# A change to a kernel

A Trainium2 kernel in Tile. Each change is traced through the code before it is run; then its result is given, and at the end why.

## The inputs

From the reference program:

~~~python
kernel_name = 'mk_hybrid_d1_jaxref_r8_6d8276'
~~~

The reference program's inputs, by name, type and shape:

~~~text
L0_attn_a_x: float32 [4, 1024, 256]
L0_attn_a_W_rvk: float32 [768, 256]
L0_attn_a_W_out: float32 [256, 256]
L0_attn_a_time_decay: float32 [256]
L0_attn_a_time_first: float32 [256]
L0_attn_b_wq: float32 [256, 256]
L0_attn_b_bq: float32 [256]
L0_attn_b_wk: float32 [256, 256]
L0_attn_b_bk: float32 [256]
L0_attn_b_wv: float32 [256, 256]
L0_attn_b_bv: float32 [256]
L0_attn_b_wg: float32 [256, 256]
L0_attn_b_bg: float32 [256]
L0_attn_b_wo: float32 [256, 256]
L0_attn_b_bo: float32 [256]
L0_attn_b_gn_w: float32 [256]
L0_attn_b_gn_b: float32 [256]
L0_attn_b_gamma: float32 [16]
L0_ffn_router_w: float32 [256, 64]
L0_ffn_router_bias: float32 [64]
L0_ffn_wg: float32 [64, 256, 64]
L0_ffn_wu: float32 [64, 256, 64]
L0_ffn_wd: float32 [64, 64, 256]
L0_ffn_swg: float32 [2, 256, 256]
L0_ffn_swu: float32 [2, 256, 256]
L0_ffn_swd: float32 [2, 256, 256]
~~~

## The kernel

This version passes the check below. Parts that the changes do not touch are left out, as marked.

~~~python
from contextlib import ExitStack
import numpy as np
import concourse.bass as bass
import concourse.tile as tile
from concourse import mybir
from concourse._compat import with_exitstack
from concourse.masks import make_identity
F32 = mybir.dt.float32
BF16 = mybir.dt.bfloat16
I32 = mybir.dt.int32
U32 = mybir.dt.uint32
AF = mybir.ActivationFunctionType
ALU = mybir.AluOpType
AX = mybir.AxisListType
# ... lines 15 to 17 left out
P = 128
D = 256
KC = D // P
SEG = 512
TT = SEG // P
E = 64
F = 64
TOPK = 4
EPS = 1e-5
H = 16
# ... lines 28 to 33 stand in the diff
    shape = list(a.shape)
    shape[axis] = n
    return a.to_broadcast(shape)
def track(steps, lo, hi):
    return [(lo + (hi - lo) * n / len(steps), step) for n, step in enumerate(steps)]
def merge(*tracks):
    for _, step in sorted((s for t in tracks for s in t), key=lambda s: s[0]):
        step()
@with_exitstack
def hybrid_kernel(ctx: ExitStack, tc: tile.TileContext, a: dict, out: bass.AP):
    nc = tc.nc
    B, T, _ = a["x"].shape
    N = B * T
    NSEG = N // SEG
    SPB = T // SEG
    NS = a["swd"].shape[0] // P
    NPAGE = (N * TOPK + E * (P - 1)) // P
    NPAIR = (NPAGE + 1) // 2
    def seg_dram(t, i):
        b, s = divmod(i, SPB)
        return t[b, s * SEG : (s + 1) * SEG, :].rearrange("(t p) d -> p t d", p=P)
    const = ctx.enter_context(tc.tile_pool(name="const", bufs=1))
    dram = ctx.enter_context(tc.tile_pool(name="dram", bufs=1, space=DRAM))
    psum = ctx.enter_context(tc.tile_pool(name="psum", bufs=3, space=PSUM))
    def bank(tag, name, shape=None):
        return psum.tile(shape or [P, SEG], F32, tag=tag, bufs=2 if tag == "C" else 3, name=name)
    ident = const.tile([P, P], F32, name="ident")
    make_identity(nc, ident)
    eps_t = const.tile([P, 1], F32, name="eps_t")
    nc.vector.memset(eps_t, EPS)
    xs = [const.tile([P, TT, D], F32, name=f"x{i}") for i in range(NSEG)]
    nc.sync.dma_start(out=xs[0], in_=seg_dram(a["x"], 0))
    ones = const.tile([P, P], BF16, name="ones")
    nc.vector.memset(ones, 1.0)
    upper = const.tile([P, P], BF16, name="upper")
    nc.gpsimd.affine_select(
        out=upper, in_=ones, compare_op=ALU.is_ge, fill=0.0, base=-1,
        pattern=[[1, P]], channel_multiplier=-1,
    )
    experts_i = const.tile([P, E], I32, name="experts_i")
    nc.gpsimd.iota(experts_i, pattern=[[1, E]], base=0, channel_multiplier=0)
    experts = const.tile([P, E], F32, name="experts")
# ... lines 76 to 81 stand in the diff
    nc.vector.tensor_copy(out=pages, in_=pages_i)
    wr_sb = const.tile([P, KC, E], F32, name="wr_sb")
    rbias = const.tile([P, E], F32, name="rbias")
    WD = KC * 2 * F
    wx = dram.tile([E, P, WD + P], F32, name="wx")
    sent = dram.tile([NPAIR * P, 2, D], F32, name="sent")
    made = dram.tile([NPAIR * P, 2, D], F32, name="made")
    rows_sent = sent.rearrange("r j d -> (r j) d")
# ... lines 90 to 95 stand in the diff
    def load_router():
        nc.sync.dma_start(out=wr_sb, in_=a["router_w"].rearrange("(k p) f -> p k f", p=P))
        nc.sync.dma_start(out=rbias, in_=a["router_bias"].partition_broadcast(P))
    def load_shared(what):
        got = []
        for n, w in enumerate(("swg", "swu", "swd")):
            t = wide(n, f"{what}{w}").rearrange("p (k f) -> p k f", f=a[w].shape[1])
            nc.sync.dma_start(out=t, in_=a[w].rearrange("(k p) f -> p k f", p=P))
            got.append(t)
        return got
    def clear_pages(zeros, lo, hi):
        nc.sync.dma_start(
            out=sent[lo * P : hi * P].rearrange("(c p) j d -> p c (j d)", p=P),
            in_=bc(zeros, 1, hi - lo),
        )
    def lay_out_experts():
        for k in range(KC):
            for j, w in enumerate((a["wg"], a["wu"])):
                c = (k * 2 + j) * F
                nc.sync.dma_start(
                    out=wx[:, :, c : c + F],
                    in_=w[k * P : (k + 1) * P, :].rearrange("p (e f) -> e p f", f=F),
                )
        for h in range(2):
            nc.sync.dma_start(
                out=wx[:, h * F : (h + 1) * F, WD:],
                in_=a["wd"][:, h * P : (h + 1) * P].rearrange("(e f) d -> e f d", f=F),
# ... lines 123 to 129 stand in the diff
            st = pool.tile([P, 6], F32, tag="ln_st", name=f"st_{i}_{t}")
            nc.vector.bn_stats(out=st, in_=xt)
            nc.vector.bn_aggr(out=mv[:, t, :], in_=st)
# ... lines 133 to 144 stand in the diff
        for k in range(KC):
            tp = bank("B", f"tp_{i}_{k}", [P, n * P])
            for t in range(n):
                nc.tensor.transpose(
                    tp[:, t * P : (t + 1) * P], xn[:, t, k * P : (k + 1) * P], ident
                )
            nc.any.tensor_copy(out=xnT[:, k, :], in_=tp)
    class Ffn:
# ... lines 153 to 160 stand in the diff
            def norm():
                st["xn"] = layernorm(pool, [xs[i][:, t, :] for t in range(TT)], nm)
                self.xnT[i] = self.turned(i)
                transposed(st["xn"], TT, self.xnT[i], nm)
            def logits():
                xnT = self.xnT[i]
                lp = bank("B", f"lp_{nm}", [P, TT, E])
                for t in range(TT):
                    for k in range(KC):
                        nc.tensor.matmul(
                            lp[:, t, :], lhsT=xnT[:, k, t * P : (t + 1) * P], rhs=wr_sb[:, k, :],
                            start=(k == 0), stop=(k == KC - 1),
                        )
                lg = pool.tile([P, TT, E], F32, tag="lg", name=f"lg_{nm}")
                nc.scalar.copy(out=lg, in_=lp)
                st["lg"] = lg
            def pick():
                lg = st["lg"]
                sel = pool.tile([P, TT, E], F32, tag="sel", name=f"sel_{nm}")
                nc.vector.tensor_add(out=sel, in0=lg, in1=bc(rbias, 1, TT))
                m8 = pool.tile([P, TT, 8], F32, tag="m8", name=f"m8_{nm}")
                ix = pool.tile([P, TT, 8], U32, tag="ix", name=f"ix_{nm}")
                for t in range(TT):
                    nc.vector.max(out=m8[:, t, :], in_=sel[:, t, :])
                    nc.vector.max_index(out=ix[:, t, :], in_max=m8[:, t, :], in_values=sel[:, t, :])
                ixf = pool.tile([P, TT, TOPK], F32, tag="ixf", name=f"ixf_{nm}")
                nc.vector.tensor_copy(out=ixf, in_=ix[:, :, :TOPK])
                oh = pool.tile([P, TT, TOPK, E], BF16, tag="oh", bufs=1, name=f"oh_{nm}")
                nc.vector.tensor_tensor(
                    out=oh.rearrange("p t k e -> p (t k) e"), in0=bc(experts, 1, TT * TOPK),
                    in1=bc(ixf.rearrange("p t k -> p (t k)"), 2, E), op=ALU.is_equal,
                )
# ... lines 193 to 264 stand in the diff
                nc.vector.tensor_mul(out=tmp, in0=oh, in1=bc(v, 2, TOPK))
                got = self.keep.tile([P, TT * TOPK], F32, tag=what, name=f"{what}_{nm}")
                nc.vector.tensor_reduce(
                    out=got, in_=tmp.rearrange("p t k e -> p (t k) e"), axis=AX.X, op=ALU.add
                )
                return got
            def weigh():
                row = of_picked(st["oh"], st["pos"], "row")
                to, sl, pg = (
                    self.keep.tile([P, TT * TOPK], U32, tag=n, bufs=b, name=f"{n}_{nm}")
                    for n, b in (("to", None), ("to_sl", 2), ("to_pg", 2))
                )
                nc.vector.tensor_copy(out=to, in_=row)
                nc.vector.tensor_scalar(
                    out=sl, in0=to, scalar1=P - 1, scalar2=1,
                    op0=ALU.bitwise_and, op1=ALU.logical_shift_left,
                )
                nc.vector.tensor_scalar(
                    out=pg, in0=to, scalar1=P.bit_length() - 1, scalar2=1,
                    op0=ALU.logical_shift_right, op1=ALU.bitwise_and,
                )
                nc.vector.tensor_scalar(
                    out=to, in0=to, scalar1=P.bit_length(), scalar2=P.bit_length(),
                    op0=ALU.logical_shift_right, op1=ALU.logical_shift_left,
                )
                nc.vector.tensor_tensor(out=to, in0=to, in1=sl, op=ALU.bitwise_or)
                nc.vector.tensor_tensor(out=to, in0=to, in1=pg, op=ALU.bitwise_or)
                st["to"] = to
                w = of_picked(st["oh"], st["lg"], "w")
                wv = w.rearrange("p (t k) -> p t k", k=TOPK)
                mx = pool.tile([P, TT], F32, tag="mx", name=f"mx_{nm}")
                nc.vector.tensor_reduce(out=mx, in_=wv, axis=AX.X, op=ALU.max)
                nc.vector.tensor_sub(out=wv, in0=wv, in1=bc(mx, 2, TOPK))
                nc.scalar.activation(out=w, in_=w, func=AF.Exp)
                sm = pool.tile([P, TT], F32, tag="sm", name=f"sm_{nm}")
                nc.vector.tensor_reduce(out=sm, in_=wv, axis=AX.X, op=ALU.add)
                nc.vector.reciprocal(out=sm, in_=sm)
                nc.vector.tensor_mul(out=wv, in0=wv, in1=bc(sm, 2, TOPK))
                self.pick[i] = dict(to=to, w=w)
            def send(t):
                for k in range(TOPK):
                    c = t * TOPK + k
                    ins = nc.gpsimd.indirect_dma_start(
                        out=rows_sent[: pairs_until(i) * 2 * P, :],
                        out_offset=bass.IndirectOffsetOnAxis(ap=st["to"][:, c : c + 1], axis=0),
                        in_=st["xn"][:, t, :], in_offset=None,
                    )
                    group = f"sends_{self.name}"
                    tc.declare_no_dep(
# ... lines 314 to 320 stand in the diff
            def up(c):
                if c == 0:
                    st["h"] = self.pool.tile([P, NS, SEG], F32, tag="sh", bufs=1, name=f"sh_{nm}")
                s = slice(c * P, (c + 1) * P)
                g, u = bank("A", f"g_{nm}_{c}"), bank("A", f"u_{nm}_{c}")
                for ps, w in ((g, self.weights[0]), (u, self.weights[1])):
                    for k in range(KC):
                        nc.tensor.matmul(
                            ps, lhsT=w[:, k, s], rhs=self.xnT[i][:, k, :],
                            start=(k == 0), stop=(k == KC - 1),
                        )
                h = st["h"][:, c, :]
                nc.scalar.activation(out=h, in_=g, func=AF.Silu)
                nc.vector.tensor_mul(out=h, in0=u, in1=h)
            def down(q):
                o = bank("C", f"o_{nm}_{q}", [P, 2, D])
                for t in range(2):
                    s = slice((2 * q + t) * P, (2 * q + t + 1) * P)
                    for c in range(NS):
                        nc.tensor.matmul(
                            o[:, t, :], lhsT=st["h"][:, c, s], rhs=self.weights[2][:, c, :],
                            start=(c == 0), stop=(c == NS - 1),
                        )
                xt = xs[i][:, 2 * q : 2 * q + 2, :]
                nc.vector.tensor_add(out=xt, in0=o, in1=xt)
            return [lambda c=c: up(c) for c in range(NS)] + [
# ... lines 347 to 354 stand in the diff
                nm = f"{self.name}{p}"
                _, got = nc.values_load_multi_w_load_instructions(
                    self.owner[p : p + 1, :], engines=[SP], min_val=0, max_val=E - 1,
                    skip_runtime_bounds_check_because="place() counts at most E - 1 experts",
                )
                x = pool.tile([P, 2, D], F32, tag="rx", bufs=4, name=f"rx_{nm}")
                w = pool.tile([P, 4, D], F32, tag="R4", bufs=4, name=f"rw_{nm}")
                w = w.rearrange("p a d -> p (a d)")[:, : 2 * (WD + P)].rearrange("p (j c) -> p j c", j=2)
                nc.sync.dma_start(out=x, in_=sent[p * P : (p + 1) * P])
                for j, e in enumerate(got):
# ... lines 365 to 367 left out
                st[p] = dict(x=x, w=w)
            def up(p):
                nm, s = f"{self.name}{p}", st[p]
                tp = bank("B", f"rt_{nm}", [P, KC, 2, P])
# ... lines 372 to 376 left out
                xT = pool.tile([P, KC, 2, P], F32, tag="rxT", bufs=2, name=f"rxT_{nm}")
                nc.vector.tensor_copy(out=xT, in_=tp)
                s["xT"] = xT
            def mid(p):
                nm, s = f"{self.name}{p}", st[p]
                gu = bank("A", f"rg_{nm}", [P, 2, P])
# ... lines 383 to 388 left out
                act = pool.tile([P, 2, P], F32, tag="rs", bufs=2, name=f"rs_{nm}")
                nc.scalar.activation(out=act[F:], in_=gu[:F], func=AF.Silu)
                h = pool.tile([P, 2, P], F32, tag="rh", bufs=2, name=f"rh_{nm}")
# ... lines 392 to 394 left out
            def down(p):
                nm, s = f"{self.name}{p}", st.pop(p)
                y = pool.tile([P, 2, D], F32, tag="ry", bufs=2, name=f"ry_{nm}")
                for c in range(2):
                    r = slice(c * F, (c + 1) * F)
                    yp = bank("B", f"rp_{nm}_{c}", [P, 2, P])
# ... lines 401 to 408 left out
            def step(p):
                if p < NPAIR:
                    load(p)
                for d, f in ((2, up), (3, mid), (4, down)):
                    if 0 <= p - d < NPAIR:
                        f(p - d)
# ... lines 415 to 420 stand in the diff
                for k in range(TOPK):
# ... lines 422 to 428 stand in the diff
            def add(t):
                for k in range(TOPK):
                    c = t * TOPK + k
                    nc.vector.scalar_tensor_tensor(
                        out=xs[i][:, t, :], in0=got[t][:, k, :], scalar=s["w"][:, c : c + 1],
                        in1=xs[i][:, t, :], op0=ALU.mult, op1=ALU.add,
# ... lines 435 to 446 stand in the diff
        rvk = pa.tile([P, KC, 3 * D], F32, name="rvk")
        wout = pa.tile([P, KC, D], F32, name="wout")
        w_t = pa.tile([P, KC], F32, name="w_t")
        u_t = pa.tile([P, KC], F32, name="u_t")
        nc.sync.dma_start(out=rvk, in_=a["W_rvk"].rearrange("(k p) d -> p k d", p=P))
        nc.sync.dma_start(out=w_t, in_=a["time_decay"])
        nc.sync.dma_start(out=u_t, in_=a["time_first"])
        nc.sync.dma_start(out=wout, in_=a["W_out"].rearrange("(k p) d -> p k d", p=P))
        load_router()
        ffn.weights = load_shared("f1_")
        nc.sync.dma_start(out=xs[1], in_=seg_dram(a["x"], 1))
        zeros = pa.tile([P, 2 * D], F32, name="zeros")
        nc.vector.memset(zeros, 0.0)
        done = 0
        for i in range(NSEG):
            if i > 1:
# ... lines 463 to 479 stand in the diff
                        ps, lhsT=rvk[:, k, lo : lo + P], rhs=st["xnT"][:, k, :],
# ... lines 481 to 549 stand in the diff
                op = bank("B", f"op_{i}_{h}", [P, 2, D])
                for t in range(2):
                    c0 = (2 * h + t) * P
                    for hf in range(KC):
                        nc.tensor.matmul(
                            op[:, t, :], lhsT=st[f"y{hf}"][:, c0 : c0 + P], rhs=wout[:, hf, :],
                            start=(hf == 0), stop=(hf == KC - 1),
# ... lines 557 to 566 stand in the diff
        nc.vector.memset(pw16[:, :Z], 0.0)
        nc.vector.memset(pw16[:, Z : Z + 1], 1.0)
        nc.vector.tensor_copy(out=pw16[:, Z + 1 : Z + 2], in_=g16)
        n = 1
        while n < CH:
            nc.vector.tensor_scalar_mul(
                out=pw16[:, Z + n + 1 : Z + 2 * n + 1], in0=pw16[:, Z + 1 : Z + n + 1],
                scalar1=pw16[:, Z + n : Z + n + 1],
            )
# ... lines 576 to 585 stand in the diff
        pw = ctx.enter_context(tc.tile_pool(name="pw", bufs=2))
        NQ = T // QS
        CPQ = QS // CH
        two = [wide(n, f"b_w{n}").rearrange("p (n k d) -> p n k d", n=2, d=D) for n in range(3)]
        wq, wk, wv, wg, wo = (two[n // 2][:, n % 2] for n in range(5))
        for n, t in (("wq", wq), ("wk", wk), ("wv", wv), ("wg_b", wg), ("wo", wo)):
# ... lines 592 to 595 left out
        bv_bc = pb.tile([P, D], F32, name="bv_bc")
        bo_bc = pb.tile([P, D], F32, name="bo_bc")
# ... lines 598 to 615 left out
        nc.gpsimd.affine_select(
            out=hmask, in_=hmask, compare_op=ALU.is_ge, fill=0.0, base=0,
            pattern=[[-HD, HPB]], channel_multiplier=1,
        )
        nc.gpsimd.affine_select(
            out=hmask, in_=hmask, compare_op=ALU.is_ge, fill=0.0, base=HD - 1,
# ... lines 622 to 624 left out
        nc.vector.tensor_scalar_mul(out=hmean, in0=bc(hmask, 2, HD), scalar1=1.0 / HD)
# ... lines 626 to 628 left out
        def normed(b, s, what):
            xnT = pw.tile([P, KC, QS], F32, tag="xnTb", bufs=1, name=f"xnT_{what}{b}_{s}")
            tiles = [xtile(b, s * CPQ + t) for t in range(CPQ)]
            xn = layernorm(pw, tiles, f"{what}{b}_{s}")
            transposed(xn, CPQ, xnT, f"{what}{b}_{s}")
            return xnT
        def project_T(dst, w, xnT, func, bias, name):
            for m in range(KC):
                ps = bank("B", f"{name}_{m}", [P, QS])
                for k in range(KC):
                    nc.tensor.matmul(
                        ps, lhsT=w[:, k, m * P : (m + 1) * P], rhs=xnT[:, k, :],
# ... lines 641 to 645 left out
        def batch(b):
# ... lines 647 to 649 left out
            def enter(j):
                s, jj = divmod(j, CPQ)
                nm = f"{b}_{j}"
                if jj == 0:
                    xnT = normed(b, s, "b")
# ... lines 655 to 663 left out
                xnT, qT, kT = seg["xnT"], seg["qT"][:, :, c], seg["kT"][:, :, c]
# ... lines 665 to 687 left out
                new = pw.tile([P, KC, P], F32, tag="S", name=f"S_{nm}")
# ... lines 689 to 755 left out
            def stats():
                values(*state["before"])
                FM = 512
                mv = pw.tile([P, KC, 2], F32, tag="gmv", name=f"gmv_{b}")
                for k in range(KC):
                    st = pw.tile([P, T // FM, 6], F32, tag="gst", name=f"gst_{b}_{k}")
# ... lines 762 to 767 left out
                scale = pw.tile([P, KC], F32, tag="gscale", name=f"gscale_{b}")
# ... lines 769 to 776 left out
                nc.scalar.activation(out=scale, in_=vp, func=AF.Sqrt, bias=eps_t)
                nc.vector.reciprocal(out=scale, in_=scale)
                nc.vector.tensor_mul(out=scale, in0=scale, in1=cols["gn_w"])
                state.update(mean=mean, scale=scale)
            def output(s):
                mean, scale = state["mean"], state["scale"]
                c = slice(s * QS, (s + 1) * QS)
                for k in range(KC):
                    nc.vector.tensor_scalar(
                        out=retT[:, k, c], in0=retT[:, k, c], scalar1=mean[:, k : k + 1],
                        scalar2=scale[:, k : k + 1], op0=ALU.subtract, op1=ALU.mult,
                    )
                    nc.vector.scalar_tensor_tensor(
                        out=gT[:, k, c], in0=retT[:, k, c], scalar=cols["gn_b"][:, k : k + 1],
                        in1=gT[:, k, c], op0=ALU.add, op1=ALU.mult,
                    )
                for t in range(s * CPQ, (s + 1) * CPQ):
                    op = bank("C", f"op_{b}_{t}", [P, D])
                    for k in range(KC):
                        nc.tensor.matmul(
                            op, lhsT=gT[:, k, t * P : (t + 1) * P], rhs=wo[:, k, :],
                            start=(k == 0), stop=(k == KC - 1),
                        )
                    xt = xtile(b, t)
                    nc.gpsimd.tensor_add(out=xt, in0=xt, in1=bo_bc)
                    nc.vector.tensor_add(out=xt, in0=op, in1=xt)
            return (
                [lambda j=j, g=g: part(j, g) for j in range(T // CH) for g in range(H // 4)]
                + [stats]
                + [lambda s=s: output(s) for s in range(NQ)]
            )
        return batch
    keep = ctx.enter_context(tc.tile_pool(name="keep", bufs=NSEG))
    pf = ctx.enter_context(tc.tile_pool(name="pf", bufs=2))
    pg = ctx.enter_context(tc.tile_pool(name="pg", bufs=2))
    f1 = Ffn("f1_", pf, keep)
    f2 = Ffn("f2_", pf, keep)
    def right(name):
        return tc.tile_pool(name=name, bufs=2, side="right", reuse_waits="tile")
    LAST = NSEG - 1
# ... lines 817 to 826 stand in the diff
                at = FIRST + b * BATCH
                batches += track(batch(b), at, at + BATCH)
            steps, gathers = track(f1.routed(pr), 0, NPAIR + 4), f1.gathers(pg)
            end = NPAIR + 4
            merge(
                steps,
                track(f1.shared(LAST), 0.5, 30),
                *([s for s in t if s[0] < end] for t in gathers),
                [s for s in batches if s[0] < end],
            )
        with right("turned") as pt:
            f2.turned = lambda i: pt.tile([P, KC, SEG], F32, tag="xnT", bufs=NSEG, name=f"xnT_f2_{i}")
# ... lines 839 to 845 stand in the diff
                *routes,
            )
# ... lines 848 to 854 stand in the diff
                for i in range(SPB, NSEG):
                    side += f2.shared(i)
                gathers = f2.gathers(pg)
                for i in range(NSEG):
                    store = lambda i=i: nc.sync.dma_start(out=seg_dram(out, i), in_=xs[i])
                    gathers.append([(max(gathers[2 * i + 1][-1][0], NPAIR) + 0.1, store)])
                merge(track(f2.routed(pr), 0, NPAIR + 4), track(side, 0.5, NPAIR), *gathers)
def _columns(v):
    return np.ascontiguousarray(v.reshape(-1, P).T)
def _layout(i):
    A, Bn, F = "L0_attn_a_", "L0_attn_b_", "L0_ffn_"
    def flat(w):
        return np.ascontiguousarray(w.transpose(1, 0, 2).reshape(w.shape[1], -1))
    return {
        "x": i[A + "x"],
        "W_rvk": np.ascontiguousarray(i[A + "W_rvk"].T),
        "W_out": np.ascontiguousarray(i[A + "W_out"].T),
        "time_decay": _columns(i[A + "time_decay"]),
        "time_first": _columns(i[A + "time_first"]),
# ... lines 874 to 890 left out
        "wd": i[F + "wd"].reshape(-1, D),
# ... lines 892 to 895 left out
def kernel(**inputs):
# ... lines 897 to 906 left out
    shape = inputs["L0_attn_a_x"].shape
# ... lines 908 to 912 left out
~~~

## The check

Each version is built for the chip and then run in the instruction-level simulator with its race detector on. The run must end, and the outputs must be finite and agree with the reference within bounds. A version can fail by a data race, a semaphore race, a deadlock, NaN or inf, wrong values, a read of memory that it has not written, or a refusal by the build. The simulator fills memory that was never written with NaN and refuses most reads of bytes that still belong to an earlier tile. Tile gives a tile its slot at its first write; tiles of one tag take their slots in the order in which the code first writes them, while other ready work may be reordered; a deadlock over slots is found when the kernel is built.

## Change 1, to the kernel above

~~~diff
--- before.py
+++ after.py
@@ -28,6 +28,7 @@
 HD = D // H
 HPB = P // HD
 CH = 128
+CAP = 60.0
 QS = 256
 def bc(ap, axis, n):
     a = ap.unsqueeze(axis)
@@ -76,6 +77,11 @@
     nc.vector.tensor_copy(out=experts, in_=experts_i)
     none = const.tile([P, E], F32, name="none")
     nc.vector.memset(none, 0.0)
+    none_b = const.tile([P, E], BF16, name="none_b")
+    nc.vector.memset(none_b, 0.0)
+    first_row = const.tile([P, P], BF16, name="first_row")
+    nc.gpsimd.memset(first_row, 0.0)
+    nc.gpsimd.memset(first_row[0:1, :], 1.0)
     pages_i = const.tile([P, 2], I32, name="pages_i")
     nc.gpsimd.iota(pages_i, pattern=[[1, 2]], base=0, channel_multiplier=2)
     pages = const.tile([P, 2], F32, name="pages")
@@ -90,6 +96,7 @@
     rows_made = made.rearrange("r j d -> (r j) d")
     def pairs_until(i):
         return min(NPAIR, (((i + 1) * SEG * TOPK + E * (P - 1)) // P + 1) // 2)
+    PACE, LAG = 2, 4.2
     big = ctx.enter_context(tc.tile_pool(name="big", bufs=1))
     def wide(n, name):
         return big.tile([P, 4 * D], F32, tag=f"wide{n}", name=name)
@@ -123,7 +130,7 @@
             )
     W, Z = 2 * CH, CH - 1
     tab = dram.tile([P, H, W], F32, name="tab")
-    def layernorm(pool, tiles, i, xn=None):
+    def layernorm(pool, tiles, i):
         n = len(tiles)
         mv = pool.tile([P, n, 2], F32, tag="ln_mv", name=f"mv_{i}")
         for t, xt in enumerate(tiles):
@@ -133,12 +140,15 @@
         rstd = pool.tile([P, n], F32, tag="ln_rstd", name=f"rstd_{i}")
         nc.scalar.activation(out=rstd, in_=mv[:, :, 1], func=AF.Sqrt, bias=eps_t)
         nc.vector.reciprocal(out=rstd, in_=rstd)
-        if xn is None:
-            xn = pool.tile([P, n, D], F32, tag="ln_xn", name=f"xn_{i}")
+        off = pool.tile([P, n], F32, tag="ln_off", name=f"off_{i}")
+        nc.vector.scalar_tensor_tensor(
+            out=off, in0=mv[:, :, 0], scalar=-1.0, in1=rstd, op0=ALU.mult, op1=ALU.mult
+        )
+        xn = pool.tile([P, n, D], F32, tag="ln_xn", name=f"xn_{i}")
         for t, xt in enumerate(tiles):
-            nc.vector.tensor_scalar(
-                out=xn[:, t, :], in0=xt, scalar1=mv[:, t, 0:1], scalar2=rstd[:, t : t + 1],
-                op0=ALU.subtract, op1=ALU.mult,
+            nc.scalar.activation(
+                out=xn[:, t, :], in_=xt, func=AF.Identity, scale=rstd[:, t : t + 1],
+                bias=off[:, t : t + 1],
             )
         return xn
     def transposed(xn, n, xnT, i):
@@ -153,8 +163,8 @@
         def __init__(self, name, pool, keep):
             self.name, self.pool, self.keep = name, pool, keep
             self.xnT, self.pick, self.turned, self.weights = {}, {}, None, None
-            self.book = dict.fromkeys(("count", "full", "upto", "shift"), none)
-            self.book["owner"] = none[:, :2]
+            self.end, self.room = none, None
+            self.upto = self.keep.tile([P, NSEG, E], F32, tag="upto", bufs=1, name=f"upto_{name}")
         def route(self, i):
             pool, nm = self.pool, f"{self.name}{i}"
             st = {}
@@ -193,72 +203,62 @@
                 st["oh"] = oh
             def rank():
                 oh = st["oh"]
-                mask = pool.tile([P, TT, E], BF16, tag="mask", name=f"mask_{nm}")
-                with nc.allow_low_precision("sums of zeros and a one"):
-                    nc.vector.tensor_reduce(
-                        out=mask, in_=oh.rearrange("p t k e -> p t e k"), axis=AX.X, op=ALU.add
-                    )
                 rk = bank("B", f"rk_{nm}", [P, TT + 1, E])
-                for t in range(TT + 1):
-                    own = t < TT
-                    if own:
-                        nc.tensor.matmul(
-                            rk[:, t, :], lhsT=upper, rhs=mask[:, t, :], start=True, stop=(t == 0)
-                        )
-                    for s in range(t):
-                        nc.tensor.matmul(
-                            rk[:, t, :], lhsT=ones, rhs=mask[:, s, :],
-                            start=(not own and s == 0), stop=(s == t - 1),
-                        )
+                terms = []
+                for k in range(TOPK):
+                    for t in range(TT):
+                        terms.append((rk[:, t, :], upper, oh[:, t, k, :]))
+                        n = TT - t
+                        terms.append((rk[:, t + 1 :, :], ones, bc(oh[:, t, k, :], 1, n)))
+                room = bc(self.room if i else none_b, 1, TT + 1)
+                nc.tensor.matmul(rk, lhsT=first_row, rhs=room, start=True, stop=False)
+                for n, (o, l, r) in enumerate(terms):
+                    nc.tensor.matmul(o, lhsT=l, rhs=r, start=False, stop=n + 1 == len(terms))
                 st["rk"] = rk
             def place():
-                rk, old = st["rk"], self.book
-                def small(n, dt=F32, shape=(P, E)):
-                    return pool.tile(list(shape), dt, tag=f"bk_{n}", name=f"{n}_{nm}")
-                count, full = small("count"), small("full")
-                nc.vector.tensor_add(out=count, in0=rk[:, TT, :], in1=old["count"])
-                whole = small("whole", I32)
-                nc.vector.tensor_scalar_add(out=whole, in0=count, scalar1=float(P - 1))
+                rk, end = st["rk"], self.end
+                total = rk[:, TT, :]
+                def small(n, dt=F32):
+                    return pool.tile([P, E], dt, tag=f"bk_{n}", bufs=1, name=f"{n}_{nm}")
+                count = small("count", I32)
+                nc.vector.tensor_scalar_add(out=count, in0=total, scalar1=float(P - 1))
                 nc.vector.tensor_scalar(
-                    out=whole, in0=whole, scalar1=P.bit_length() - 1, scalar2=None,
+                    out=count, in0=count, scalar1=P.bit_length() - 1, scalar2=None,
                     op0=ALU.logical_shift_right,
                 )
-                nc.vector.tensor_copy(out=full, in_=whole)
-                new, upto, jump = small("new"), small("upto"), small("jump")
-                nc.vector.tensor_sub(out=new, in0=full, in1=old["full"])
+                new, jump, more = small("new"), small("jump"), small("more")
+                nc.vector.tensor_copy(out=new, in_=count)
+                upto = self.upto[:, i, :]
                 nc.vector.tensor_tensor_scan(
-                    out=upto, data0=none, data1=new, initial=old["upto"][:, E - 1 : E],
-                    op0=ALU.add, op1=ALU.add,
-                )
-                nc.vector.tensor_sub(out=jump, in0=upto, in1=full)
+                    out=upto, data0=none, data1=new,
+                    initial=self.upto[:, i - 1, E - 1 : E] if i else 0.0, op0=ALU.add, op1=ALU.add,
+                )
+                nc.vector.tensor_sub(out=jump, in0=upto, in1=new)
                 nc.vector.scalar_tensor_tensor(
-                    out=jump, in0=jump, scalar=float(P), in1=old["shift"],
-                    op0=ALU.mult, op1=ALU.subtract,
+                    out=jump, in0=jump, scalar=float(P), in1=end, op0=ALU.mult, op1=ALU.subtract
                 )
                 pos, far = (pool.tile([P, TT, E], F32, tag=n, name=f"{n}_{nm}") for n in ("pos", "far"))
-                nc.vector.tensor_add(out=pos, in0=rk[:, :TT, :], in1=bc(old["count"], 1, TT))
-                limit = small("limit")
-                nc.vector.tensor_scalar_mul(out=limit, in0=old["full"], scalar1=float(P))
-                nc.vector.tensor_tensor(out=far, in0=pos, in1=bc(limit, 1, TT), op=ALU.is_ge)
-                nc.vector.tensor_mul(out=far, in0=far, in1=bc(jump, 1, TT))
-                nc.vector.tensor_add(out=pos, in0=pos, in1=far)
-                nc.vector.tensor_add(out=pos, in0=pos, in1=bc(old["shift"], 1, TT))
-                shift = small("shift")
                 nc.vector.scalar_tensor_tensor(
-                    out=shift, in0=new, scalar=0.0, in1=jump, op0=ALU.is_gt, op1=ALU.mult
-                )
-                nc.vector.tensor_add(out=shift, in0=shift, in1=old["shift"])
-                before, ex = small("before", shape=(P, 2, E)), small("ex", shape=(P, 2))
-                nc.vector.tensor_tensor(
-                    out=before, in0=bc(upto, 1, 2), in1=bc(pages, 2, E), op=ALU.is_le
-                )
-                nc.vector.tensor_reduce(out=ex, in_=before, axis=AX.X, op=ALU.add)
-                nc.vector.scalar_tensor_tensor(
-                    out=ex, in0=ex, scalar=float(E), in1=ex, op0=ALU.is_lt, op1=ALU.mult
-                )
-                owner = small("owner", shape=(P, 2))
-                nc.vector.tensor_add(out=owner, in0=ex, in1=old["owner"])
-                self.book = dict(count=count, full=full, upto=upto, shift=shift, owner=owner)
+                    out=far, in0=rk[:, :TT, :], scalar=0.0, in1=bc(jump, 1, TT),
+                    op0=ALU.is_ge, op1=ALU.mult,
+                )
+                nc.vector.tensor_add(out=far, in0=far, in1=bc(end, 1, TT))
+                nc.vector.tensor_add(out=pos, in0=rk[:, :TT, :], in1=far)
+                if i + 1 < NSEG:
+                    nc.vector.scalar_tensor_tensor(
+                        out=more, in0=new, scalar=float(P), in1=jump, op0=ALU.mult, op1=ALU.add
+                    )
+                    nc.vector.scalar_tensor_tensor(
+                        out=more, in0=new, scalar=0.0, in1=more, op0=ALU.is_gt, op1=ALU.mult
+                    )
+                    self.end = pool.tile([P, E], F32, tag="bk_end", name=f"end_{nm}")
+                    nc.vector.tensor_add(out=self.end, in0=end, in1=more)
+                    self.room = pool.tile([P, E], BF16, tag="bk_room", name=f"room_{nm}")
+                    with nc.allow_low_precision("whole numbers from -127 to 0"):
+                        nc.vector.scalar_tensor_tensor(
+                            out=self.room, in0=new, scalar=-float(P), in1=total,
+                            op0=ALU.mult, op1=ALU.add,
+                        )
                 st["pos"] = pos
             def of_picked(oh, v, what):
                 tmp = pool.tile([P, TT, TOPK, E], F32, tag="tmp", bufs=1, name=f"{what}t_{nm}")
@@ -314,7 +314,7 @@
                         ins.ins, group=group, reason="each token has a row of its own"
                     )
                     tc.add_to_no_dep_group(group, ins.ins)
-            return [norm, logits, pick, rank, place, weigh] + [lambda t=t: send(t) for t in range(TT)]
+            return [norm, logits, pick, rank, place, weigh], [lambda t=t: send(t) for t in range(TT)]
         def shared(self, i):
             nm = f"{self.name}{i}"
             st = {}
@@ -347,8 +347,18 @@
                 lambda q=q: down(q) for q in range(TT // 2)
             ]
         def plan(self):
+            before = self.pool.tile([P, 2, NSEG * E], F32, tag="tmp", bufs=1, name=f"before_{self.name}")
+            nc.vector.tensor_tensor(
+                out=before, in0=bc(self.upto.rearrange("p s e -> p (s e)"), 1, 2),
+                in1=bc(pages, 2, NSEG * E), op=ALU.is_le,
+            )
+            taking = self.pool.tile([P, 2], F32, tag="taking", bufs=1, name=f"taking_{self.name}")
+            nc.vector.tensor_reduce(out=taking, in_=before, axis=AX.X, op=ALU.add)
             self.owner = self.pool.tile([P, 2], I32, tag="plan", bufs=1, name=f"owner_{self.name}")
-            nc.vector.tensor_copy(out=self.owner, in_=self.book["owner"])
+            nc.vector.tensor_copy(out=self.owner, in_=taking)
+            nc.vector.tensor_scalar(
+                out=self.owner, in0=self.owner, scalar1=E - 1, scalar2=None, op0=ALU.bitwise_and
+            )
         def routed(self, pool):
             st = {}
             def load(p):
@@ -415,6 +425,7 @@
             return [lambda p=p: step(p) for p in range(NPAIR + 4)]
         def gather(self, i, pool):
             nm, s = f"{self.name}{i}", self.pick[i]
+            ready = [min(NPAIR, pairs_until(i) + PACE * t) for t in range(TT)]
             got = {}
             def fetch(t):
                 y = pool.tile([P, TOPK, D], F32, tag="gy", bufs=3, name=f"gy_{nm}_{t}")
@@ -422,7 +433,7 @@
                     c = t * TOPK + k
                     nc.gpsimd.indirect_dma_start(
                         out=y[:, k, :], out_offset=None,
-                        in_=rows_made[: pairs_until(i) * 2 * P, :],
+                        in_=rows_made[: ready[t] * 2 * P, :],
                         in_offset=bass.IndirectOffsetOnAxis(ap=s["to"][:, c : c + 1], axis=0),
                     )
                 got[t] = y
@@ -435,12 +446,11 @@
                     )
             return [lambda t=t: fetch(t) for t in range(TT)], [lambda t=t: add(t) for t in range(TT)]
         def gathers(self, pool, last=NSEG):
-            at, out = 0, []
+            out = []
             for i in range(last):
-                at = max(at, pairs_until(i) + 5)
+                at = pairs_until(i) + 4.5
                 fetch, add = self.gather(i, pool)
-                out += [track(fetch, at, at + 8), track(add, at + 4.1, at + 12.1)]
-                at += 8
+                out += [track(fetch, at, at + PACE * TT), track(add, at + LAG, at + LAG + PACE * TT)]
             return out
     def stage_1(ctx: ExitStack, ffn, pf):
         pa = ctx.enter_context(tc.tile_pool(name="pa", bufs=1))
@@ -463,17 +473,23 @@
                 nc.sync.dma_start(out=xs[i], in_=seg_dram(a["x"], i))
             clear_pages(zeros, done, pairs_until(i))
             done = pairs_until(i)
-        nc.scalar.activation(out=w_t, in_=w_t, func=AF.Exp)
-        nc.vector.tensor_scalar_mul(out=w_t, in0=w_t, scalar1=-1.0)
+        w_neg = pa.tile([P, KC], F32, name="w_neg")
+        nc.scalar.activation(out=w_neg, in_=w_t, func=AF.Exp)
+        nc.vector.tensor_scalar_mul(out=w_t, in0=w_neg, scalar1=-1.0)
+        u_cap, cap = pa.tile([P, KC], F32, name="u_cap"), pa.tile([P, 1], F32, name="cap")
+        nc.vector.tensor_scalar(
+            out=u_cap, in0=u_t, scalar1=-1.0, scalar2=CAP, op0=ALU.mult, op1=ALU.add
+        )
+        nc.vector.memset(cap, CAP)
         carry = {}
         def wkv(i):
             st = {}
             def norm():
                 xn = layernorm(pf, [xs[i][:, t, :] for t in range(TT)], f"a{i}")
-                st["xnT"] = pa.tile([P, KC, SEG], F32, tag="xnTa", bufs=1, name=f"xnT_a{i}")
+                st["xnT"] = pa.tile([P, KC, SEG], F32, tag="xnTa", bufs=2, name=f"xnT_a{i}")
                 transposed(xn, TT, st["xnT"], f"a{i}")
             def project(hf, what):
-                ps = bank("B", f"rvk_{i}_{hf}_{what}")
+                ps = bank("A", f"rvk_{i}_{hf}_{what}")
                 lo = what * D + hf * P
                 for k in range(KC):
                     nc.tensor.matmul(
@@ -481,69 +497,62 @@
                         start=(k == 0), stop=(k == KC - 1),
                     )
                 return ps
-            def work(tag, hf, width=SEG, bufs=None):
+            def work(tag, hf, width=SEG, bufs=2):
                 return pa.tile([P, width], F32, tag=tag, bufs=bufs, name=f"{tag}_{i}_{hf}")
             def inputs(hf):
-                r, v, k = work("r", hf), work("v", hf), work("k", hf)
+                r, v, k = work("r", hf, bufs=3), work("v", hf, bufs=3), work("k", hf)
                 nc.scalar.copy(out=k, in_=project(hf, 2))
                 nc.scalar.copy(out=v, in_=project(hf, 1))
                 nc.scalar.activation(out=r, in_=project(hf, 0), func=AF.Sigmoid)
                 st[hf] = dict(r=r, v=v, k=k)
-            def maxima(hf):
+            def start(t, hf, n, first):
+                if i % SPB == 0:
+                    nc.vector.memset(t[:, 0:1], first)
+                else:
+                    nc.vector.tensor_copy(out=t[:, 0:1], in_=carry[hf][n][:, SEG:])
+                carry.setdefault(hf, {})[n] = t
+            def weights(hf):
                 s = st[hf]
-                k, u, w = s["k"], u_t[:, hf : hf + 1], w_t[:, hf : hf + 1]
-                o, p, q = (work(n, hf, SEG + 1) for n in "opq")
-                for n, (t, first) in enumerate(((o, -1e38), (p, 0.0), (q, 0.0))):
-                    if i % SPB == 0:
-                        nc.gpsimd.memset(t[:, 0:1], first)
-                    else:
-                        nc.gpsimd.tensor_copy(out=t[:, 0:1], in_=carry[hf][:, n : n + 1])
+                k = s["k"]
+                o = work("o", hf, SEG + 1, bufs=3)
+                start(o, hf, "o", -1e38)
                 nc.vector.tensor_tensor_scan(
-                    out=o[:, 1:], data0=w.to_broadcast([P, SEG]), data1=k, initial=o[:, 0:1],
-                    op0=ALU.add, op1=ALU.max,
-                )
-                before, after = o[:, :SEG], o[:, 1:]
-                a2, b1, a1, b2 = (work(n, hf) for n in ("a2", "b1", "a1", "b2"))
-                nc.vector.tensor_sub(out=a2, in0=before, in1=after)
-                nc.scalar.activation(out=a2, in_=a2, func=AF.Exp, bias=w)
-                nc.gpsimd.tensor_sub(out=b2, in0=k, in1=after)
-                nc.scalar.activation(out=b2, in_=b2, func=AF.Exp)
-                nc.gpsimd.tensor_sub(out=b1, in0=k, in1=before)
-                nc.vector.tensor_scalar(
-                    out=a1, in0=b1, scalar1=u, scalar2=0.0, op0=ALU.add, op1=ALU.max
-                )
-                nc.scalar.activation(out=a1, in_=a1, func=AF.Exp, scale=-1.0)
-                nc.vector.tensor_scalar(
-                    out=b1, in0=b1, scalar1=u, scalar2=0.0, op0=ALU.add, op1=ALU.min
-                )
-                nc.scalar.activation(out=b1, in_=b1, func=AF.Exp)
-                s.update(o=o, p=p, q=q, a1=a1, b1=b1, a2=a2, b2=b2)
+                    out=o[:, 1:], data0=w_t[:, hf : hf + 1].to_broadcast([P, SEG]), data1=k,
+                    initial=o[:, 0:1], op0=ALU.add, op1=ALU.max,
+                )
+                nc.vector.tensor_sub(out=k, in0=k, in1=o[:, :SEG])
+                a2, b2, c = (work(n, hf) for n in ("a2", "b2", "c"))
+                nc.scalar.activation(out=a2, in_=k, func=AF.Relu, bias=w_neg[:, hf : hf + 1])
+                nc.scalar.activation(
+                    out=b2, in_=k, func=AF.Relu, scale=-1.0, bias=w_t[:, hf : hf + 1]
+                )
+                nc.scalar.activation(
+                    out=c, in_=k, func=AF.Relu, scale=-1.0, bias=u_cap[:, hf : hf + 1]
+                )
+                nc.scalar.activation(out=a2, in_=a2, func=AF.Exp, scale=-1.0)
+                nc.scalar.activation(out=b2, in_=b2, func=AF.Exp, scale=-1.0)
+                nc.scalar.activation(out=c, in_=c, func=AF.Exp, scale=-1.0, bias=cap)
+                s.update(a2=a2, b2=b2, c=c)
             def sums(hf):
                 s = st[hf]
-                v, p, q, a2, b2 = (s[n] for n in ("v", "p", "q", "a2", "b2"))
+                v, a2, b2, c = (s[n] for n in ("v", "a2", "b2", "c"))
+                p, q = (work(n, hf, SEG + 1, bufs=3) for n in "pq")
+                start(q, hf, "q", 0.0)
+                start(p, hf, "p", 0.0)
                 nc.vector.tensor_tensor_scan(
                     out=q[:, 1:], data0=a2, data1=b2, initial=q[:, 0:1], op0=ALU.mult, op1=ALU.add
                 )
-                nc.gpsimd.tensor_mul(out=b2, in0=b2, in1=v)
+                nc.vector.tensor_mul(out=b2, in0=b2, in1=v)
                 nc.vector.tensor_tensor_scan(
                     out=p[:, 1:], data0=a2, data1=b2, initial=p[:, 0:1], op0=ALU.mult, op1=ALU.add
                 )
-                if (i + 1) % SPB:
-                    carry[hf] = work(f"carry{hf}", hf, 3, bufs=2)
-                    for n, t in enumerate((s["o"], p, q)):
-                        nc.gpsimd.tensor_copy(out=carry[hf][:, n : n + 1], in_=t[:, SEG:])
-            def ratio(hf):
-                s = st[hf]
-                r, v, p, q, a1, b1 = (s[n] for n in ("r", "v", "p", "q", "a1", "b1"))
-                y = pa.tile([P, SEG], F32, tag=f"y{hf}", name=f"y_{i}_{hf}")
-                num, den = s["a2"], s["b2"]
-                nc.vector.tensor_mul(out=den, in0=a1, in1=q[:, :SEG])
-                nc.vector.tensor_add(out=den, in0=den, in1=b1)
-                nc.gpsimd.tensor_mul(out=num, in0=a1, in1=p[:, :SEG])
-                nc.gpsimd.tensor_mul(out=b1, in0=b1, in1=v)
-                nc.gpsimd.tensor_add(out=num, in0=num, in1=b1)
+                y = pa.tile([P, SEG], F32, tag=f"y{hf}", bufs=2, name=f"y_{i}_{hf}")
+                num, den = a2, b2
+                nc.vector.tensor_add(out=den, in0=c, in1=q[:, :SEG])
                 nc.vector.reciprocal(out=den, in_=den)
-                nc.gpsimd.tensor_mul(out=num, in0=num, in1=r)
+                nc.vector.tensor_mul(out=num, in0=c, in1=v)
+                nc.vector.tensor_add(out=num, in0=num, in1=p[:, :SEG])
+                nc.vector.tensor_mul(out=num, in0=num, in1=s["r"])
                 nc.vector.tensor_mul(out=y, in0=num, in1=den)
                 st[f"y{hf}"] = y
             def output(h):
@@ -557,10 +566,7 @@
                         )
                 xt = xs[i][:, 2 * h : 2 * h + 2, :]
                 nc.vector.tensor_add(out=xt, in0=op, in1=xt)
-            steps = [norm]
-            for hf in range(KC):
-                steps += [lambda f=f, hf=hf: f(hf) for f in (inputs, maxima, sums, ratio)]
-            return steps + [lambda h=h: output(h) for h in range(TT // 2)]
+            return norm, inputs, weights, sums, output
         g16 = const.tile([H, 1], F32, name="g16")
         nc.sync.dma_start(out=g16, in_=a["gamma"])
         pw16 = pf.tile([H, W], F32, tag="lg", name="pw16")
@@ -576,10 +582,23 @@
             n *= 2
         nc.sync.dma_start(out=tab.rearrange("m h w -> h m w"), in_=bc(pw16, 1, P))
         lay_out_experts()
-        for s in wkv(0) + ffn.route(0):
-            s()
-        for i in range(NSEG - 1):
-            merge(track(ffn.shared(i), 0.5, 1), track(wkv(i + 1) + ffn.route(i + 1), 0.5, 1))
+        tracks = []
+        for i in range(NSEG):
+            norm, inputs, weights, sums, output = wkv(i)
+            at = 2 * i
+            tracks.append([(at - 2.9, norm)])
+            for hf in range(KC):
+                tracks.append([
+                    (at + hf - 2 + 0.1 * n, lambda f=f, hf=hf: f(hf))
+                    for n, f in ((0, inputs), (10, weights), (20, sums))
+                ])
+            tracks.append(track([lambda f=output, h=h: f(h) for h in range(TT // 2)], at + 1.6, at + 1.7))
+            choose, send = ffn.route(i)
+            tracks.append(track(choose, at + 1.8, at + 3.3))
+            tracks.append(track(send, at + 3.3, at + 3.4))
+            if i + 1 < NSEG:
+                tracks.append(track(ffn.shared(i), at + 2.2, at + 4.2))
+        merge(*tracks)
         ffn.plan()
     def stage_2(ctx: ExitStack):
         pb = ctx.enter_context(tc.tile_pool(name="pb", bufs=1))
@@ -817,10 +836,11 @@
     BATCH = 40
     FIRST = pairs_until(SPB - 1) + 18
     with ExitStack() as held:
-        with right("pr1") as pr:
-            f1.turned = lambda i: pr.tile([P, KC, SEG], F32, tag="R4", bufs=4, name=f"xnT_f1_{i}")
+        with right("turned1") as pt, ExitStack() as inner:
+            f1.turned = lambda i: pt.tile([P, KC, SEG], F32, tag="xnT", bufs=3, name=f"xnT_f1_{i}")
             with ExitStack() as own:
                 stage_1(own, f1, pf)
+            pr = inner.enter_context(right("pr1"))
             batch = stage_2(held)
             batches = []
             for b in range(B):
@@ -839,7 +859,8 @@
             routes = []
             for i in range(NSEG - SPB):
                 at = FIRST + (1 + i / SPB) * BATCH
-                routes.append(track(f2.route(i), at, at + BATCH / SPB))
+                choose, send = f2.route(i)
+                routes.append(track(choose + send, at, at + BATCH / SPB))
             merge(
                 *([s for s in t if s[0] >= end] for t in gathers),
                 [s for s in batches if s[0] >= end],
@@ -848,7 +869,8 @@
             held.close()
             f2.weights = load_shared("f2_")
             for i in range(NSEG - SPB, NSEG):
-                merge(track(f2.route(i), 0, 1), track(f2.shared(i - NSEG + SPB), 0, 1))
+                choose, send = f2.route(i)
+                merge(track(choose + send, 0, 1), track(f2.shared(i - NSEG + SPB), 0, 1))
             f2.plan()
             with tc.tile_pool(name="pr2", bufs=2, reuse_waits="tile") as pr:
                 side = []
~~~

### Trace

1. The hunks in order.
 - Constants: `CAP`, `none_b`, `first_row`, `PACE`, `LAG`.
 - `layernorm`: new tag `ln_off`; the normalisation moves to `nc.scalar.activation`.
 - `Ffn`: `book` gives way to `end`, `room` and `upto` (keep pool, `bufs=1`).
 - `rank`: one PSUM group over `rk` [128, 5, 64], seeded by a matmul.
 - `place`: new arithmetic, tags `bk_*`.
 - `route` returns two lists; `plan` counts over all `upto`.
 - `gather`/`gathers`: range `ready[t]`, new times.
 - `stage_1`: wkv in scaled form, tags r, v, k, o, p, q, a2, b2, c, y, `xnTa`; projections in bank A; tracks by time.
 - Pools: `turned1` with `bufs=3`, `pr1` opened after stage 1.

2. `layernorm`. `off` is `(mean * -1) * rstd`, and the activation gives `rstd*x + off`, which is (x - mean)*rstd. The Trainium skill states that an ACTIVATE computes func(scale*in + bias) with [128,1] pointer operands. All operands are SBUF F32, and `rstd` and `off` are written just above. The visible callers pass no `xn`. Closed.

3. `rank`. Does the seed reach every column, and do later matmuls add? `first_row` is one only in partition 0, so the seed output is `room[0, e]` on all 128 rows. It covers 5*64 = 320 fp32, 1280 bytes, one bank, with `start=True`. All 32 later matmuls have `start=False` on subsets. The skill page on PSUM says the bit is set on columns the first matmul writes and that later ones add there, in issue order. Trip k=0, t=0: `rk[:,0]` gets the strict upper count, and `rk[:,1:]` gets ones times a broadcast of 4 blocks; shapes [128,4,64] match. Last trip k=3, t=3: `rk[:,4:]`, n=1, carrying `stop`. No second group opens in that bank while it is live.
 `room` is equal across rows, because column block TT sums all partitions, so reading row 0 loses nothing. Its values lie in -127..0, exact in BF16.

4. `place`. With total = -127 and no new tokens, (-127+127)>>7 = 0, so new = 0 and room stays -127. With total = 1, new = 1 and room = -127. With total = 128, new = 1 and room = 0. A rank below zero goes to `rk + end`, the tail of the last page. A rank at or above zero goes to `rk + end + jump` = (upto-new)*128 + rk. `more` is new*128 + jump where new > 0, so `end` becomes upto*128. At i=0 `end` is `none`, written, and `initial` is 0.0; later it is slice i-1, written one place earlier. Every vector instruction has at most one PSUM tensor input, either `rk` or `total`. `bk_end` and `bk_room` have two slots; value i is read only in segment i+1.

5. `upto` shared by f1 and f2 at `bufs=1`. Can f2 block f1? Slots are taken at first write: f1 writes first, its last read is `f1.plan`, and f2's first write is in `f2.route`, coded later. The order closes this.
 In `plan`, the count of entries `<= page` is the flat index s*64+e of the owner, because `upto` rises along the flattened array. `& 63` yields e; a page past the end counts NSEG*64 and gives 0. Both are in the 0..63 range of the register load.

6. `gathers`. pairs_until(i) = 8(i+1)+32, so segments are 8 apart, equal to PACE*TT. `down` for pair p runs at time p+4. Fetch t comes at pairs_until+4.5+2t, when pairs through pairs_until+2t are written; the declared range ends at pair `ready[t]`, capped at NPAIR. Every needed row precedes the fetch in code order.
 Slots of `gy` (3): fetches at 0, 2, 4, 6; adds at 4.2, 6.2 and so on. Fetch 3 takes slot 0 after 4.2, and the next segment's first fetch at 8 follows add 1 at 6.2. No cycle. Last adds come 14.7 after pairs_until, before the batch at +18; `store` is placed after both its add and NPAIR.

7. Stage 1 times with at = 2i: norm at-2.9, inputs at+hf-2, weights one later, sums two later, output at+1.6, choose at+1.8..3.05, sends at+3.3. Tags in order of first write:
 - k, two slots: the inputs of time 0 need the slot read by the weights of time -1. Free.
 - r and v, three slots: written at t, last read t+2, slot wanted again at t+3. Free.
 - a2, b2, c, two slots: written t, read t+1, wanted t+2. Free.
 - o, three slots, shared by both hf: the fourth tile (i=1, hf=1) takes the slot of (0,0), whose last column was copied by (1,0); it copies from (0,1), still in its slot. p and q alike.
 - y per hf and `xnTa`, two slots: last reads precede reuse.
 
 Ties at time 0 join different stages, so no tag order changes.

8. `ln_xn`, two slots in `pf`, is shared by wkv and route: a2 at 1.1, f0 at 1.8, a3 at 3.1, f1 at 3.8. Does a3 or f1 meet f0 before its sends at 3.3? a3 takes a2's slot; f1 wants f0's after 3.4. Free. `oh` and `tmp` with one slot finish at 3.05 before 4.3. `sh`: shared(i) ends before at+4.2, where the next begins. `xnT` of `turned1` needs one live tile in code order, and has three slots. `rk` in bank B lives 2.55 to 2.8 of three slots.

9. Wkv numbers. `k` becomes d = k - o_before. a2 = exp(-relu(d - w)) equals exp(before + w - after); b2 = exp(-relu(w - d)) equals exp(k - after). c = exp(60 - relu(60 - u - d)) = exp(min(d+u, 60)). The ratio (c*v + p)/(c + q) is the former one divided through by a1.
 First column: before = -1e38, d = 1e38, finite; a2 = 0, b2 = 1, c = e^60, about 1.1e26; den = 1.1e26 and its reciprocal is normal. Afterwards q >= 1, so den never reaches zero. Past the cap, q is negligible beside 1e26. `w_neg` is written before `w_t` is overwritten; `u_cap` and `cap` precede any use. At i % SPB == 0 the memset branch is taken, so `carry` is never read unset.

10. Pools. `pr1` enters `inner` after `own` closes and leaves before `turned1`, so the right side stays last-in first-out. The late-bound `pt` in `f1.turned` is called only in stage 1, before `pt` is rebound. Space: wkv buffers grow from about 28 to 63 KiB, while `pr1` (about 36 KiB) no longer overlaps stage 1. In stage 2, `turned1` adds 12 KiB; that phase's tiles are largely omitted, so no total can be formed.

11. Forecast: no fault follows from the printed lines. The riskiest new access is the seeded PSUM group in `rank`, closed by the full-width `start=True` matmul; the remaining doubt is space in stage 2. The version should pass.

Verdict before the run: it passes the check (chance of passing: 77 in 100).

### Result

The version passed the check. It also gave the right result on a Trainium2 chip.

## Why change 1 passed

A near version deadlocked:

~~~text
DeadlockException: Deadlock detected!
Tile o_1_0_355 (needed by I-356, InstTensorCopy from kernel.py::512) is waiting for a slot of tag 'o' of pool 'pa' (bufs=2); all of that tag's slots are held by o_0_0_235, o_0_1_313.
Tile q_1_0_468 (needed by I-469, InstTensorCopy from kernel.py::512) is waiting for a slot of tag 'q' of pool 'pa' (bufs=2); all of that tag's slots are held by q_0_0_300, q_0_1_342.
Tile p_1_0_467 (needed by I-470, InstTensorCopy from kernel.py::512) is waiting for a slot of tag 'p' of pool 'pa' (bufs=2); all of that tag's slots are held by p_0_0_299, p_0_1_341.
[cut]
~~~

From that version to this one:

~~~diff
--- before.py
+++ after.py
@@ -515,5 +515,5 @@
                 s = st[hf]
                 k = s["k"]
-                o = work("o", hf, SEG + 1)
+                o = work("o", hf, SEG + 1, bufs=3)
                 start(o, hf, "o", -1e38)
                 nc.vector.tensor_tensor_scan(
@@ -537,5 +537,5 @@
                 s = st[hf]
                 v, a2, b2, c = (s[n] for n in ("v", "a2", "b2", "c"))
-                p, q = work("p", hf, SEG + 1), work("q", hf, SEG + 1)
+                p, q = (work(n, hf, SEG + 1, bufs=3) for n in "pq")
                 start(q, hf, "q", 0.0)
                 start(p, hf, "p", 0.0)
~~~

The likeliest place to break was the carry between wkv segments. `start` first writes the new tile with `nc.vector.tensor_copy(out=t[:, 0:1], in_=carry[hf][n][:, SEG:])`, so the write that needs a slot also reads the old tile. Both halves share one tag. In the near version the default of `work`, two, left `o_0_0` and `o_0_1` holding both slots when `o_1_0` came to its first write. `o_0_0` could not be released until that very copy had read it, and `o_0_1` still awaited the copy for `o_1_1`. The message prints this: I-356, a tensor copy, needs `o_1_0` while all slots of `o` are held by those two tiles. It says the same for `q` and `p`.

`work("o", hf, SEG + 1, bufs=3)` and the same count in `(work(n, hf, SEG + 1, bufs=3) for n in "pq")` prevent it. `o_1_0` takes the third slot and its copy is the last reader of `o_0_0`. `o_1_1` then takes that slot and copies from `o_0_1`, still in place. Later segments rotate likewise.

The deciding rule, that a slot is taken at first write, comes from the check's text; that it stays held until the tile's last read is inferred from the message, in which both older tiles still hold their slots. The passing version also gave the right result on the chip.

The trace in hindsight. Step 7 decided it: it gave `o`, `p` and `q` three slots and followed the fourth tile to "the slot of (0,0), whose last column was copied by (1,0)". It did not say outright that two slots would deadlock. Recounted: 32 matmuls after the seed, pairs_until(i) = 8(i+1)+32, last add 14.7 after it, 36 KiB of `pr1` and 12 KiB of `turned1` all hold; the wkv buffers come to about 62 KiB, where step 10 gives 63. Step 10 rested on left-out lines for the space total in stage 2; the pass settles that it fits.

To carry over. When state is carried by a first write that copies from an older tile of the same tag, count the older tiles that are still to be copied, and check that the tag has at least one slot more.
